# Relational graph convolution with basis weights, residual path and batch normalisation

A Trainium2 kernel in raw Bass, and a series of changes to it. Each change is traced through the code, then its result is given.

The kernel normalises the node features, forms their products with all relation matrices on the tensor engine, and stores these rows to `table` in HBM. DMA loads of the edge arrays are turned into per-tile columns by tensor-engine transposes into `mps`, and the vector engine counts its reads of them on `s_me`. A flag computed from the edge arrays then selects one of two branches on every engine: the fast one sums tiles through one-hot matmuls into rotating PSUM banks and adds each unit to a window of `acc`, while the fallback handles one tile per loop trip with gather and scatter-add and transposes the sums back through `aps`. As blocks of `acc` are complete, `sum_halves` combines their two partition halves, and the normalisation statistics are taken. Engines are ordered only by explicit semaphore counts.

## The inputs

The reference program's inputs, by name, type and shape:

~~~text
x: float32 [12500, 64]
src: int32 [200000]
dst: int32 [200000]
edge_type_64: int32 [200000]
edge_weight1: float32 [200000, 1]
L0_gnn_basis: float32 [64, 64, 64]
L0_gnn_comp: float32 [64, 64]
L0_gnn_bias: float32 [64]
L0_gnn_res_w: float32 [64, 64]
L0_gnn_res_b: float32 [64]
L0_gnn_gamma: float32 [64]
L0_gnn_beta: float32 [64]
~~~

## The kernel

This version passes the check below. Parts that the changes do not touch are left out, as marked.

~~~python
import math
from contextlib import ExitStack
import concourse.bass as bass
from concourse import mybir
F32 = mybir.dt.float32
I32 = mybir.dt.int32
BF16 = mybir.dt.bfloat16
ALU = mybir.AluOpType
ACT = mybir.ActivationFunctionType
AX = mybir.AxisListType.X
P = 128
BANK = 512
LN_EPS = 1e-5
BN_EPS = 1e-5
GT = 8
GE = GT * P
CLS = 8
NZB = 4
ZT = 4
NZS = 4
NY = 36
NOH = 20
UT = 4
NAP = 4
LAG = 2
LNT = 14
HEAD = 512
HC = 4
HB = 8
NRING = 8
HEAD_ENDS = (209, 296, 362, 418, 467, HEAD)
HEAD_NODES = (5, 6, 7, 8, 9, 9)
SUM_NODES = 256
HALF = 32
NABS = 8
NHOH = 5
NHP = 3
REL_STEP = 1
WIN_BLOCK = 12
WINS = (36, 40, 46, 50, 54, 60, 64, 68, 72, 76, 82)
WIN = max(WINS)
DONE_GROUP, DONE_NODES, DONE_STEP = 176, 9216, 5
REGS = 32
SP_EVERY, SP_FIRST, NSP = 50, 58, 3
ACT_BATCH, ACT_REST, ACT_EPI, ACT_TILES, NACT = 13, 64, 10, 9, 2
def rgcn_kernel(nc, x, src, dst, etype, weight, basis, comp, bias, res_w, res_b, gamma, beta, out):
    N, F = x.shape
    E = src.shape[0]
    R = comp.shape[0]
    NT = math.ceil(N / P)
    LAST = N - (NT - 1) * P
    NQ = NT // 2
    NCH = math.ceil(NT * P / BANK)
    NCLS = R // CLS
    NG = math.ceil(E / GE)
    LE = E - (NG - 1) * GE
    NTILES = math.ceil(E / P)
    HG = HEAD // GT
    NGZ = NG - HG
    GA, GB = math.ceil(NGZ / 2), NGZ // 2
    EH = HEAD * P
    HR = HEAD // HC
    NHB = HEAD // HB
    NHK = len(HEAD_ENDS)
    NZT = NTILES - HEAD
    NLN = NT // LNT
    assert NLN + 2 == F // CLS + 1 and NT % 2 == 0 and NT % LNT == 0 and CLS * F == BANK and F == 64 and R == 2 * HALF
    assert 64 < GB <= GA <= P and HEAD % GT == 0 and HEAD % HB == 0 and HR <= P and len(WINS) * WIN_BLOCK == NGZ
    NU = GT // UT
    units = [range(u * UT, min((u + 1) * UT, NZT)) for u in range(math.ceil(NZT / UT))]
    seq = [(HEAD + t, u, k, len(tiles)) for u, tiles in enumerate(units) for k, t in enumerate(tiles)]
    assert len(seq) == NZT
    unit_end = [n for n, (_, _, k, size) in enumerate(seq) if k == size - 1]
    act_tile_at = []
    for a in range(ACT_TILES):
        rows = (a + 1) * P
        if rows <= ACT_BATCH * NHB:
            act_tile_at.append(rows * (NZT * 0.82) / (ACT_BATCH * NHB) + 60)
        else:
            act_tile_at.append(NZT * 0.82 + (rows - ACT_BATCH * NHB) * 0.36 + 45)
    owner, queue_at, nsp, nact = {}, 0, 0, 0
    for u, tiles in enumerate(units):
        queue_at += len(tiles)
        if u >= len(units) - NU or u % NU < NU - 1:
            continue
        if nact < ACT_TILES and queue_at >= act_tile_at[nact]:
            owner[unit_end[u]] = ("act", nact)
            nact += 1
        elif queue_at >= SP_FIRST + SP_EVERY * nsp + nsp + nact:
            owner[unit_end[u]] = ("sp", nsp)
            nsp += 1
    assert nact == ACT_TILES
    tiles_of_queue = {q: [t for t in sorted(owner) if owner[t][0] == q] for q in ("sp", "act")}
    pool_tiles = [t for t in range(NZT) if t not in owner]
    pool_nth = {t: q for q, t in enumerate(pool_tiles)}
    def window(u):
        return WINS[u // (WIN_BLOCK * NU)]
    chunk_of = [sum(t >= end for end in HEAD_ENDS) for t in range(HEAD)]
    chunk_from = (0,) + HEAD_ENDS[:-1]
    METAS = ["key", "lo", "hi", ("idx", 0), ("rel", 0), ("wgt", 0), ("idx", 1), ("rel", 1), ("wgt", 1), "hstats", "zstats"]
    METAS_AT = 4
    HKEYS_AT, ZROWS_AT = 2, 3
    EPI = 2 * BANK
    NEPI = math.ceil(NT * P / EPI)
    EPI_EARLY = DONE_NODES // EPI
# ... lines 106 to 109 left out
    DUMP = NT * P
    ROWS = DUMP + P
# ... lines 112 to 120 left out
    HEAD_FROM, HEAD_UNTIL = 4, unit_end[done_unit] - 2 * NOH
# ... lines 122 to 129 left out
    table = nc.dram_tensor("z_table", [NCLS * N * CLS, F], F32)
    accd = nc.dram_tensor("acc_rows", [ROWS, F], F32)
    hd = nc.dram_tensor("head_rows", [NHB, P, HB * F], F32)
    wd = nc.dram_tensor("w_full", [P, HALF * F], F32)
    with ExitStack() as ctx:
        def sb(name, shape, dt=F32):
            return ctx.enter_context(nc.sbuf_tensor(name, shape, dt))
        def sem(name):
            return ctx.enter_context(nc.semaphore(name))
        ARENA = NT * P + SUM_NODES + 16
        NCLEAR, NSC = math.ceil(ARENA / 2048), SUM_NODES * HALF // 2048
# ... lines 141 to 153 left out
        def rest(size):
            free[0] += size
            assert free[0] <= NCH * BANK
            return rflat[:, free[0] - size:free[0]]
# ... lines 158 to 217 left out
        wdiff = sb("wdiff", [P, P])
        gdst = sb("gdst", [P, 2])
        gnum = sb("gnum", [P, 4])
        gidx = sb("gidx", [P, 1], I32)
        gsidx = sb("gsidx", [P, 1], I32)
        gy = sb("gy", [P, F])
        gyn = sb("gyn", [P, F])
        gsum = sb("gsum", [P, F])
        zps = ctx.enter_context(nc.psum_tensor("zps", [P, NZB, BANK], F32))
        aps = ctx.enter_context(nc.psum_tensor("aps", [P, 2, BANK], F32))
        mps = ctx.enter_context(nc.psum_tensor("mps", [P, 2, BANK], F32))
        mflat = mps[:, :, :].rearrange("p b n -> p (b n)")
        s_x = [sem(f"s_x{c}") for c in range(NLN)]
        s_small, s_basis = sem("s_small"), sem("s_basis")
        s_hsrc, s_hin = sem("s_hsrc"), sem("s_hin")
        s_zin = sem("s_zin")
        s_pad = sem("s_pad")
        s_cst, s_pc = sem("s_cst"), sem("s_pc")
        s_xc, s_sq, s_var, s_dev, s_ln = (sem(n) for n in ("s_xc", "s_sq", "s_var", "s_dev", "s_ln"))
# ... lines 237 to 263 left out
        AHEAD = 2
# ... lines 265 to 292 left out
        def bank_of(job):
            return zps[:, at[job] % NZB, :]
        NST = NCLS // ZT
        STORES = [(t, h) for t in range(NT) for h in range(NST)]
        zview = table[:, :].rearrange("(n r) f -> n (r f)", r=R)
        def head_due(n):
            return max(0, min(NHB, int((62 + 3.05 * n - 34) / (1.28 * HB))))
        def evac_done_of_store(n):
            return 1 + ZT * (n + 1)
        def table_landed(e):
            for k in range(NZS):
                e.wait_ge(s_zst[k], 16 * len(range(k, len(STORES), NZS)))
        def head_stored(e):
            for k in range(NRING):
                e.wait_ge(s_hst[k], 16 * len(range(k, NHB, NRING)))
        def fast_path_flag(e):
            e.wait_ge(s_flag, 1)
            return e.value_load(flag_i[0:1, 0:1], min_val=0, max_val=1)
        def fetch(e, regs, t, r, to, landed):
            ch, g = divmod(seq[t][1] // NU, GA)
            if r % REGS == 0:
                e.load(regs, last_rows[g:g + 1, ch, r:r + REGS])
            at_row = e.snap(regs[r % REGS], min_val=0, max_val=NCLS * N * CLS - 1)
            e.dma_start(to[r:r + 1, :], table[bass.ds(at_row, 1), :]).then_inc(landed, 16)
        def head_psum(t):
            return (mps[:, 0, :], mps[:, 1, :], zps[:, 0, :])[t % NHP]
        def unit_psum(u):
            return (aps[:, 0, :], aps[:, 1, :], zps[:, 1, :], zps[:, 2, :])[u % NAP]
        def halves_psum(n):
            return (zps[:, 0, :], zps[:, NZB - 1, :], mps[:, 0, :], mps[:, 1, :])[n % NZB]
        block = ctx.enter_context(nc.Block())
        @block.sync
        def _(e):
            xv = x[0:(NT - 1) * P, :].rearrange("(t p) f -> p t f", p=P)
            for c in range(NLN):
                t0, t1 = c * LNT, min((c + 1) * LNT, NT - 1)
                e.dma_start(xr[:, t0:t1, :], xv[:, t0:t1, :]).then_inc(s_x[c], 16)
            e.wait_ge(s_pad, 1)
            e.dma_start(xr[0:LAST, NT - 1, :], x[(NT - 1) * P:N, :]).then_inc(s_x[NLN - 1], 16)
            e.wait_ge(s_pad, 2)
            for arr, to in ((dst, dst_i), (src, src_i), (etype, ety_i), (weight, wgt_f)):
                g1 = EH + GA * GE
                e.dma_start(to[0:GA, 0, :], arr[EH:g1].rearrange("(g n) -> g n", n=GE)).then_inc(s_zin, 16)
                e.dma_start(to[0:64, 1, :], arr[g1:g1 + 64 * GE].rearrange("(g n) -> g n", n=GE)).then_inc(s_zin, 16)
                e.dma_start(to[64:GB - 1, 1, :], arr[g1 + 64 * GE:(NG - 1) * GE].rearrange("(g n) -> g n", n=GE)).then_inc(s_zin, 16)
                e.dma_start(to[GB - 1:GB, 1, 0:LE], arr[E - LE:E].rearrange("(g n) -> g n", n=LE)).then_inc(s_zin, 16)
                if arr is not weight:
                    e.dma_start(to[GB - 1:GB, 1, LE:GE], arr[E - (GE - LE):E].rearrange("(g n) -> g n", n=GE - LE)).then_inc(s_zin, 16)
            def store_head(b):
                e.wait_ge(s_hg[b % NRING], 16 * HB * (b // NRING + 1))
                e.dma_start(hd[b, :, :], ring[:, b % NRING, :, :].rearrange("p i f -> p (i f)")).then_inc(s_hst[b % NRING], 16)
            stored = 0
            for n, (t, h) in enumerate(STORES):
                if n == 0:
                    e.wait_ge(s_wcopy, 2 * F // CLS)
                    e.dma_start(wd[:, :], wcopy.rearrange("p r f -> p (r f)")).then_inc(s_wd, 16)
                while stored < head_due(n):
                    store_head(stored)
                    stored += 1
                e.wait_ge(s_ez, evac_done_of_store(n))
                rows = LAST if t == NT - 1 else P
                e.dma_start(zview[t * P:t * P + rows, h * ZT * BANK:(h + 1) * ZT * BANK],
                            zst[0:rows, n % NZS, :, :].rearrange("p k n -> p (k n)")).then_inc(s_zst[n % NZS], 16)
            for b in range(stored, NHB):
                store_head(b)
            flag = fast_path_flag(e)
            with e.If(flag < 1):
                e.wait_ge(s_me, len(METAS))
                head_stored(e)
                whole = E // P
                for arr, to in ((src, idx_all), (dst, rel_all[:, :].bitcast(I32)), (etype, acc_i), (weight, wgt_all)):
                    e.dma_start(to[:, 0:whole], arr[0:whole * P].rearrange("(t p) -> p t", p=P),
                                allow_slow_non_contiguous=True).then_inc(s_g["ld"], 16)
                    e.dma_start(to[0:E - whole * P, whole:whole + 1], arr[whole * P:E].rearrange("(p t) -> p t", t=1)).then_inc(s_g["ld"], 16)
                    if arr is not weight:
                        e.dma_start(to[E - whole * P:P, whole:whole + 1],
                                    arr[whole * P:whole * P + P - (E - whole * P)].rearrange("(p t) -> p t", t=1)).then_inc(s_g["ld"], 16)
                e.wait_ge(s_g["zero"], 1)
                av = accd[:, :].rearrange("(p t) f -> p (t f)", p=P)
                width = ROWS // P * F
                cuts = list(range(0, width, 2048)) + [width]
                for a, b in zip(cuts, cuts[1:]):
                    e.dma_start(av[:, a:b], zflat[:, 0:b - a]).then_inc(s_g["clr"], 16)
                e.wait_ge(s_g["add"], 16 * NTILES)
                e.wait_ge(s_g["clr"], 16 * (len(cuts) - 1))
                e.dma_start(xo, accd[0:NT * P, :].rearrange("(t p) f -> p t f", p=P)).then_inc(s_g["back"], 16)
                e.wait_ge(s_sum, 1)
            with e.Else():
                e.wait_ge(s_ez, emptied[s_ez])
                e.wait_ge(s_wd, 16)
                e.dma_start(wf.rearrange("p r f -> p (r f)"), wd[:, :]).then_inc(s_wf, 16)
# ... lines 384 to 406 left out
        def _(e):
            e.memset(ident[:, :], 0.0).then_inc(s_pc, 1)
            e.memset(stack2[:, :], 0.0).then_inc(s_pc, 1)
            e.memset(lower[:, :], 0.0).then_inc(s_pc, 1)
            e.memset(ones[:, :], 1.0)
            e.wait_ge(s_pc, 3)
            e.affine_select(out=ident[:, :], in_=ident[:, :], compare_op=ALU.not_equal, fill=1.0,
                            base=0, pattern=[[-1, P]], channel_multiplier=1).then_inc(s_cst, 1)
            e.affine_select(out=lower[:, :], in_=lower[:, :], compare_op=ALU.is_ge, fill=1.0,
                            base=0, pattern=[[1, P]], channel_multiplier=-1).then_inc(s_cst, 1)
            e.affine_select(out=stack2[:, :], in_=stack2[:, :], compare_op=ALU.not_equal, fill=1.0,
                            base=0, pattern=[[-1, F]], channel_multiplier=1).then_inc(s_pc, 1)
            e.wait_ge(s_pc, 4)
            e.affine_select(out=stack2[:, :], in_=stack2[:, :], compare_op=ALU.not_equal, fill=1.0,
                            base=-F, pattern=[[-1, F]], channel_multiplier=1).then_inc(s_cst, 1)
            e.iota(iota[:, :], [[1, max(HEAD_NODES) * HALF]], base=0, channel_multiplier=0,
                   allow_small_or_imprecise_dtypes=True).then_inc(s_cst, 1)
            e.iota(dumprow[:, :], [[1, 1]], base=DUMP, channel_multiplier=1,
                   allow_small_or_imprecise_dtypes=True).then_inc(s_cst, 1)
            e.wait_ge(s_hidx, 1)
            for t in range(HEAD):
                b, i = divmod(t, HB)
                if i == 0 and b >= NRING:
                    e.wait_ge(s_hst[b % NRING], 16 * (b // NRING))
                e.indirect_dma_start(out=ring[:, b % NRING, i, :], out_offset=None, in_=x,
                                     in_offset=bass.IndirectOffsetOnAxis(ap=idx_all[:, t:t + 1], axis=0)
                                     ).then_inc(s_hg[b % NRING], 16)
            flag = fast_path_flag(e)
            table_landed(e)
            with e.If(flag < 1):
                e.wait_ge(s_g["me"], 1)
                e.wait_ge(s_g["clr"], 16 * math.ceil(ROWS // P * F / 2048))
                with e.Fori(0, NTILES) as t:
                    e.tensor_copy(gidx[:, :], idx_all[:, bass.ds(t, 1)]).then_inc(s_g["idx"], 1)
                    e.wait_ge(s_g["idx"], t + 1)
                    e.sem_inc(s_g["go"], 1)
                    e.indirect_dma_start(out=gy[:, :], out_offset=None, in_=table[:, :],
                                         in_offset=bass.IndirectOffsetOnAxis(ap=gidx[:, :], axis=0)).then_inc(s_g["y"], 16)
                    e.wait_ge(s_g["sum"], t + 1)
                    e.sem_inc(s_g["go"], 1)
                    e.indirect_dma_start(out=accd[:, :], out_offset=bass.IndirectOffsetOnAxis(ap=gsidx[:, :], axis=0),
                                         in_=gsum[:, :], in_offset=None, compute_op=ALU.add).then_inc(s_g["add"], 16)
                    e.wait_ge(s_g["add"], t * 16 + 16)
            with e.Else():
                e.wait_ge(s_me, len(METAS))
                for q, t in enumerate(pool_tiles):
                    col = seq[t][0]
                    if q >= NY:
                        e.wait_ge(s_agg, pool_tiles[q - NY] + 1)
                    e.indirect_dma_start(out=ys[:, q % NY, :], out_offset=None, in_=table[:, :],
                                         in_offset=bass.IndirectOffsetOnAxis(ap=idx_all[:, col:col + 1], axis=0)
                                         ).then_inc(s_y[q % NY], 16)
        @block.scalar
        def _(e):
            def head_rows(arr):
                return arr[0:EH].rearrange("(p n) -> p n", p=HR)
# ... lines 463 to 473 left out
            def take(job, to, frm):
                e.wait_ge(s_pz, at[job] + 1)
                e.activation(to, frm, ACT.Copy).then_inc(s_ez, 1)
            def square(c):
                e.wait_ge(s_xc, c + 1)
                if c >= 2:
                    e.wait_ge(s_var, c - 1)
                e.activation(sq[:, c % 2, :, :], xr[:, c * LNT:(c + 1) * LNT, :], ACT.Square).then_inc(s_sq, 1)
            def deviation(c):
                e.wait_ge(s_var, c + 1)
                e.activation(mom[:, 3, c * LNT:(c + 1) * LNT], mom[:, 2, c * LNT:(c + 1) * LNT], ACT.Sqrt).then_inc(s_dev, 1)
            def first_part(n):
# ... lines 486 to 495 left out
                if kind == "w":
# ... lines 497 to 499 left out
                    e.activation(wcopy[F:P, :, o], frm[F:P, HALF:R], ACT.Copy).then_inc(s_wcopy, 1)
                e.activation(to, frm, ACT.Relu if kind == "x" else ACT.Copy).then_inc(s_p1, 1)
            def second_part(c):
                n = X0 + c
                w = min(BANK, NT * P - c * BANK)
                e.wait_ge(s_rem, n + 1)
                e.activation(xp[F:P, c, 0, 0:w], rem[F:P, n % 2, 0:w], ACT.Copy).then_inc(s_p2, 1)
# ... lines 507 to 533 left out
            products(NCH - 1)
            e.wait_ge(s_cols, 16 * 8)
            for n in range(NEPI):
                w = epi_width[n]
                e.wait_ge(s_pz, at["r", n] + 1)
                e.activation(res[:, n, 0:w], bank_of(("r", n))[:, 0:w], ACT.Relu, bias=cols[:, 1:2]).then_inc(s_ez, 1)
            def shifted(n):
                w = epi_width[n]
                e.wait_ge(s_e1, n + 1)
                e.activation(acc[:, n * EPI:n * EPI + w], halves_psum(n)[:, 0:w], ACT.Relu, bias=cols[:, 0:1]).then_inc(s_eh, 1)
            flag = fast_path_flag(e)
            with e.If(flag >= 1):
                def clear(to):
                    w = to.shape[1]
                    return e.activation(to, ones[:, 0:1].broadcast_to([P, w]), ACT.Copy, scale=0.0)
                head_stored(e)
                e.wait_ge(s_me, len(METAS))
                for a in range(0, ARENA, 2048):
                    clear(acc[:, a:min(a + 2048, ARENA)]).then_inc(s_acc, 1)
                table_landed(e)
                for a in range(0, SUM_NODES * HALF, 2048):
# ... lines 555 to 558 left out
                def fetch_rows(count):
                    for n in range(fetched_rows[0], min(fetched_rows[0] + count, ACT_TILES * P)):
                        a, r = divmod(n, P)
                        if r == 0 and a >= NACT:
                            e.wait_ge(s_agg, tiles_of_queue["act"][a - NACT] + 1)
                        fetch(e, regs, tiles_of_queue["act"][a], r, act_rows[:, a % NACT, :], s_act[a % NACT])
                        fetched_rows[0] = n + 1
                for kind, n, *_ in sums:
                    if kind == "centre":
# ... lines 568 to 571 left out
                        e.wait_ge(s_hsq, n + 1)
                        e.activation(hs[:, n % 2, :, :], hs[:, n % 2, :, :], ACT.Relu).then_inc(s_hrelu, 1)
                    elif kind == "spread":
                        e.wait_ge(s_hvar, n + 1)
                        e.activation(hm[:, n % 2, 2, :], hm[:, n % 2, 1, :], ACT.Sqrt).then_inc(s_hdev, 1)
                    elif kind == "factor":
                        e.wait_ge(s_hrelu, n + 1)
                        e.wait_ge(s_hw, n + 1)
                        for i in range(HB):
                            t = n * HB + i
                            if t >= NABS:
                                e.wait_ge(s_hagg, t - NABS + 1)
                            e.activation(ab[:, t % NABS, 0, :], hs[:, n % 2, i, :], ACT.Identity, scale=hw[:, n % 2, i, 0:1])
                            e.activation(ab[:, t % NABS, 1, :], hs[:, n % 2, i, :], ACT.Identity,
# ... lines 586 to 611 left out
        def _(e):
            steps = {s_dv: 0, s_tail: 0, s_g["fix"]: 0}
            def link(ins, s=s_dv):
                steps[s] += 1
                ins.then_inc(s, 1)
                e.wait_ge(s, steps[s])
# ... lines 618 to 621 left out
            def take_head(to_all):
                return e.tensor_copy(to_all[:, 0:HEAD].rearrange("p (g i) -> p i g", i=HC),
                                     mflat[:, 0:HC * P].rearrange("p (i g) -> p i g", i=HC)[:, :, 0:HR])
            def centre(c):
                t0, t1 = c * LNT, (c + 1) * LNT
                e.wait_ge(s_x[c], 32 if c == NLN - 1 else 16)
                link(e.tensor_reduce(mom[:, 0, t0:t1], xr[:, t0:t1, :], AX, ALU.add))
                link(e.tensor_scalar(mom[:, 1, t0:t1], mom[:, 0, t0:t1], 1.0 / F, None, ALU.mult))
                e.tensor_tensor(xr[:, t0:t1, :], xr[:, t0:t1, :],
                                mom[:, 1, t0:t1].unsqueeze(2).broadcast_to([P, LNT, F]), ALU.subtract).then_inc(s_xc, 1)
            def variance(c):
                t0, t1 = c * LNT, (c + 1) * LNT
                e.wait_ge(s_sq, c + 1)
                link(e.tensor_reduce(mom[:, 2, t0:t1], sq[:, c % 2, :, :], AX, ALU.add))
                e.tensor_scalar(mom[:, 2, t0:t1], mom[:, 2, t0:t1], 1.0 / F, LN_EPS, ALU.mult, ALU.add).then_inc(s_var, 1)
            def scale(c):
                t0, t1 = c * LNT, (c + 1) * LNT
                e.wait_ge(s_dev, c + 1)
                e.reciprocal(mom[:, 3, t0:t1], mom[:, 3, t0:t1]).then_inc(s_ln, 1)
# ... lines 641 to 679 left out
            def stats_of_head():
                e.tensor_copy(base_h.rearrange("p (g i) -> p i g", i=HC),
                              mps[0:1, 0, 0:HC * P].rearrange("p (i g) -> p i g", i=HC)[:, :, 0:HR])
                e.tensor_copy(span_h.rearrange("p (g i) -> p i g", i=HC),
                              mps[0:1, 1, 0:HC * P].rearrange("p (i g) -> p i g", i=HC)[:, :, 0:HR]).then_inc(s_me, 1)
                link(e.engine_nop())
                for k, (a, b) in enumerate(zip(chunk_from, HEAD_ENDS)):
# ... lines 687 to 695 left out
            def stats_of_groups():
# ... lines 697 to 699 left out
                e.tensor_reduce(spans, mps[0:1, 1, 0:NU * NGZ].rearrange("p (h k g) -> p h k g", h=NU, g=WIN_BLOCK),
                                AX, ALU.max).then_inc(s_me, 1)
                e.wait_ge(s_me, len(METAS))
                e.tensor_reduce(flag_f[:, 0:1], base_i[:, done_unit + 1:NGZ * NU], AX, ALU.min)
                for k, w in enumerate(WINS):
# ... lines 705 to 710 left out
            def tiles_of(a):
                return a[0:HR, :].rearrange("p (c n) -> p c n", c=HC)
            def base_of_tiles():
                return hspan[0:HR, 0, :].unsqueeze(2).broadcast_to([HR, HC, P])
# ... lines 715 to 721 left out
                link(e.scalar_tensor_tensor(out=hkey_f[0:HR, :], in0=hkey_f[0:HR, :], scalar=float(HALF), in1=hmod_i[0:HR, :],
                                            op0=ALU.mult, op1=ALU.add))
                link(e.tensor_scalar(hmask_f[0:HR, :], hety_i[0:HR, :], float(HALF), None, ALU.is_ge))
                link(e.tensor_tensor(hhi_f[0:HR, :], hlo_f[0:HR, :], hmask_f[0:HR, :], ALU.mult))
                e.tensor_tensor(hlo_f[0:HR, :], hlo_f[0:HR, :], hhi_f[0:HR, :], ALU.subtract).then_inc(s_met, 1)
            def rows_of_table(ch, g):
                def parts(a):
                    return a[0:g, ch, :].rearrange("p (h n) -> p h n", h=NU)
                low, high, span = (gstat[0:g, ch, k, :] for k in range(3))
                e.wait_ge(s_zin, 16 * 19)
                e.tensor_reduce(low, parts(dst_i), AX, ALU.min)
                e.scalar_tensor_tensor(out=last_rows[0:g, ch, :], in0=src_i[0:g, ch, GE - P:GE], scalar=float(R),
                                       in1=ety_i[0:g, ch, GE - P:GE], op0=ALU.mult, op1=ALU.add)
                link(e.tensor_reduce(high, parts(dst_i), AX, ALU.max))
                e.tensor_tensor(parts(rel_f), parts(dst_i), low.unsqueeze(2).broadcast_to([g, NU, UT * P]), ALU.subtract)
                e.tensor_tensor(span, high, low, ALU.subtract)
                e.scalar_tensor_tensor(out=idx_f[0:g, ch, :], in0=src_i[0:g, ch, :], scalar=float(R),
                                       in1=ety_i[0:g, ch, :], op0=ALU.mult, op1=ALU.add).then_inc(s_met, 1)
            def take_meta(n):
                what = METAS[n]
# ... lines 742 to 746 left out
                elif n < 3:
                    take_head({"key": rel_all, "lo": wgt_all, "hi": hi_all}[what]).then_inc(s_me, 1)
                else:
                    to_all = {"idx": idx_all, "rel": rel_all, "wgt": wgt_all}[what[0]]
                    c0, g = HEAD + what[1] * GA * GT, (GA, GB)[what[1]]
                    e.tensor_copy(to_all[:, c0:c0 + g * GT].rearrange("p (g i) -> p i g", i=GT),
                                  mflat.rearrange("p (i g) -> p i g", i=GT)[:, :, 0:g]).then_inc(s_me, 1)
            for kind, *n in order:
                if kind == "norm":
# ... lines 756 to 777 left out
            def moments(n):
                w = epi_width[n]
                y = acc[:, n * EPI:n * EPI + w]
                e.wait_ge(s_eh, n + 1)
                e.tensor_tensor(y, y, res[:, n, 0:w], ALU.add).then_inc(s_ey, 1)
                e.wait_ge(s_ey, n + 1)
                if n < NEPI - 1:
                    e.bn_stats(bst[:, n, :], y).then_inc(s_bst, 1)
                else:
                    e.bn_stats(bst[0:F, n, :], y[0:F, :])
                    e.bn_stats(bst[F:P, n, :], y[F:P, 0:w - (P - LAST)]).then_inc(s_bst, 1)
            flag = fast_path_flag(e)
            with e.If(flag < 1):
# ... lines 791 to 793 left out
                link(e.scalar_tensor_tensor(out=idx_all[:, 0:NTILES], in0=idx_all[:, 0:NTILES], scalar=float(R),
                                            in1=acc_i[:, 0:NTILES], op0=ALU.mult, op1=ALU.add), s_g["fix"])
                e.memset(acc[:, :], 0.0).then_inc(s_g["me"], 1)
                table_landed(e)
                e.memset(zflat[:, 0:2048], 0.0).then_inc(s_g["zero"], 1)
                e.wait_ge(s_g["me"], 1)
                with e.Fori(0, NTILES) as t:
# ... lines 801 to 804 left out
                    e.wait_ge(s_g["row"], t + 1)
                    e.tensor_scalar(geq[:, :], mps[:, 0, 0:P], gdst[:, 0:1], None, ALU.is_equal).then_inc(s_g["mul"], 1)
                    e.tensor_tensor(gnum[:, 1:2], dumprow[:, :], gdst[:, 0:1], ALU.subtract)
                    e.wait_ge(s_g["mul"], t * 4 + 2)
# ... lines 809 to 818 left out
                    e.wait_ge(s_g["mm"], t + 1)
                    e.tensor_copy(gsum[:, :], mps[:, 1, 0:F]).then_inc(s_g["sum"], 1)
                for q in range(NQ):
                    e.wait_ge(s_g["tp"], q + 1)
                    e.tensor_copy(acc[0:F, 2 * q * P:(2 * q + 1) * P], aps[0:F, q % 2, 0:P])
                    e.tensor_copy(acc[F:P, (2 * q + 1) * P:(2 * q + 2) * P], aps[F:P, q % 2, 0:P]).then_inc(s_g["back"], 1)
                e.engine_nop().then_inc(s_sum, 1)
                for n in range(EPI_EARLY):
                    moments(n)
            with e.Else():
                regs = [[e.alloc_register(f"off{k}_{i}") for i in range(HB)] for k in range(2)]
                bases = [e.alloc_register(f"base{k}") for k in range(GT)]
                added, heads = [0], []
                def add_up(u):
                    added[0] += 1
                    if u % GT == 0:
                        e.load(bases, base_i[0:1, u:u + GT])
                    base = e.snap(bases[u % GT], min_val=0, max_val=N - 1)
                    e.wait_ge(s_agg, unit_end[u] + 1)
                    e.wait_ge(s_acc, u + NCLEAR)
                    win = acc[:, bass.ds(base, window(u))]
                    e.tensor_tensor(win, win, unit_psum(u)[:, 0:window(u)], ALU.add).then_inc(s_acc, 1)
                def add_head(t):
                    b, i = divmod(t, HB)
                    w = HEAD_NODES[chunk_of[t]] * HALF
                    off = e.snap(regs[b % 2][i], min_val=0, max_val=SUM_NODES * HALF - w)
                    e.wait_ge(s_hagg, t + 1)
                    e.wait_ge(s_hadd, t)
                    e.wait_ge(s_flush, NSC * (chunk_of[t] + 1))
                    win = sacc[:, bass.ds(off, w)]
                    e.tensor_tensor(win, win, head_psum(t)[:, 0:w], ALU.add).then_inc(s_hadd, 1)
                for kind, t, *_ in sums:
                    if kind == "tile":
                        col, u, k, size = seq[t]
                        w = window(u)
                        if t >= NOH:
                            e.wait_ge(s_agg, t - NOH + 1)
                        e.tensor_scalar(oh[:, t % NOH, 0:w], iota[:, 0:w], rel_all[:, col:col + 1], wgt_all[:, col:col + 1],
                                        ALU.is_equal, ALU.mult).then_inc(s_oh, 1)
                        if k == size - 1 and u >= LAG:
                            add_up(u - LAG)
                        if t - NOH - 1 in epi_after:
                            moments(epi_after.index(t - NOH - 1))
                    elif kind == "centre":
                        b = t
                        rows = hs[:, b % 2, :, :]
                        e.load(regs[b % 2], off_i[0:1, b * HB:(b + 1) * HB])
                        e.wait_ge(s_hld[b % 2], 16 * (b // 2 + 1))
                        link(e.tensor_reduce(hm[:, b % 2, 0, :], rows, AX, ALU.add), s_tail)
                        link(e.tensor_scalar(hm[:, b % 2, 0, :], hm[:, b % 2, 0, :], 1.0 / F, None, ALU.mult), s_tail)
                        e.tensor_tensor(rows, rows, hm[:, b % 2, 0, :].unsqueeze(2).broadcast_to([P, HB, F]),
                                        ALU.subtract).then_inc(s_hc, 1)
                    elif kind == "spread":
                        e.wait_ge(s_hsq, t + 1)
                        link(e.tensor_reduce(hm[:, t % 2, 1, :], hsq[:, :, :], AX, ALU.add), s_tail)
                        e.tensor_scalar(hm[:, t % 2, 1, :], hm[:, t % 2, 1, :], 1.0 / F, LN_EPS, ALU.mult, ALU.add).then_inc(s_hvar, 1)
                    elif kind == "factor":
                        e.wait_ge(s_hdev, t + 1)
# ... lines 877 to 891 left out
                    elif kind == "flush":
                        base = e.value_load(chunk_i[0:1, t:t + 1], min_val=0, max_val=N - 1)
                        e.wait_ge(s_rel, t + 1)
                        e.wait_ge(s_acc, NCLEAR + added[0])
                        win = acc[0:F, bass.ds(base, SUM_NODES)]
                        e.tensor_tensor(win, win, zps[0:F, NZB - 1, 0:SUM_NODES], ALU.add).then_inc(s_hout, 1)
                        e.wait_ge(s_hout, t + 1)
                for u in range(len(units) - LAG, len(units)):
                    add_up(u)
                e.wait_ge(s_acc, len(units) + NCLEAR)
                e.engine_nop().then_inc(s_sum, 1)
            for n in range(EPI_EARLY, NEPI):
# ... lines 904 to 934 left out
        def _(e):
            def transpose(to, frm, k):
                return e.matmul(to, lhsT=frm, rhs=ident[0:k, 0:k], is_transpose=True, start=True, stop=True)
            def bank(job):
                if at[job] >= NZB:
                    e.wait_ge(*nth[jobs[at[job] - NZB]])
                return bank_of(job)
            def head_tiles(frm):
                for i in range(HC):
                    last = transpose(mflat[:, i * P:i * P + HR], frm[0:HR, i * P:(i + 1) * P], HR)
                return last
# ... lines 946 to 961 left out
            def transposed_x(c):
                b = bank(("x", c))
                t0, t1 = c * BANK // P, min((c + 1) * BANK // P, NT)
                e.wait_ge(s_dup, c + 1)
                for t in range(t0, t1):
                    last = transpose(b[:, (t - t0) * P:(t - t0 + 1) * P],
                                     xdup[:, c % 2, t - t0, :, :].rearrange("p a f -> p (a f)"), P)
                last.then_inc(s_pz, 1)
            def three_parts(to, stationary, moving):
                for a, (px, pw) in enumerate(((0, 0), (0, 1), (1, 2))):
                    last = e.matmul(to, lhsT=stationary(px, pw), rhs=moving(px, pw), start=(a == 0), stop=(a == 2))
                return last
            def product(c, t):
                b = bank(("z", c, t))
                ch, n0 = divmod(t * P, BANK)
                if c == 0 and n0 == 0:
                    e.wait_ge(s_xo, ch + 1)
                    e.wait_ge(s_p2, X0 + ch + 1)
                three_parts(b, lambda px, pw: xp[:, ch, px, n0:n0 + P],
                            lambda px, pw: wp[:, pw, c * CLS:(c + 1) * CLS, :].rearrange("p r f -> p (r f)")).then_inc(s_pz, 1)
            def residual(c):
                b = bank(("r", c))
                for ch in range(2 * c, min(2 * c + 2, NCH)):
                    tiles = min(BANK, NT * P - ch * BANK) // P
                    for h in range(2):
                        last = three_parts(
                            b[h * F:(h + 1) * F, (ch - 2 * c) * 2 * P:(ch - 2 * c) * 2 * P + tiles // 2 * P],
                            lambda px, pw: wp[:, pw, R, :],
                            lambda px, pw: xp[:, ch, px, 0:tiles * P].rearrange("p (t a n) -> p t a n", a=2, n=P)[:, :, h, :])
                last.then_inc(s_pz, 1)
            def meta(n):
                what = METAS[n]
                if n:
                    e.wait_ge(s_me, n)
                if what == "hstats":
                    for k in range(2):
                        for i in range(HC):
                            last = transpose(mps[0:1, k, i * P:i * P + HR], hspan[0:HR, k, i:i + 1], HR)
                    last.then_inc(s_mt, 1)
                elif what == "zstats":
                    for k, b in ((0, 0), (2, 1)):
                        for h in range(NU):
                            transpose(mps[0:1, b, h * NGZ:h * NGZ + GA], gstat[0:GA, 0, k, h:h + 1], GA)
                            last = transpose(mps[0:1, b, h * NGZ + GA:(h + 1) * NGZ], gstat[0:GB, 1, k, h:h + 1], GB)
                    last.then_inc(s_mt, 1)
                elif n < 3:
                    e.wait_ge(s_met, 1)
                    head_tiles({"key": hkey_f, "lo": hlo_f, "hi": hhi_f}[what]).then_inc(s_mt, 1)
                else:
# ... lines 1011 to 1013 left out
                    for i in range(GT):
                        last = transpose(mflat[:, i * P:i * P + g], frm[0:g, ch, i * P:(i + 1) * P], g)
                    last.then_inc(s_mt, 1)
            for c in range(NCH + AHEAD):
                if c < NCH:
# ... lines 1019 to 1021 left out
                if c >= AHEAD:
                    for t in range((c - AHEAD) * 4, min((c - AHEAD + 1) * 4, NT)):
                        for r in range(NCLS):
                            product(r, t)
            for n in range(NEPI):
                residual(n)
            def sum_halves(n):
                if n == 0:
                    e.wait_ge(s_ez, emptied[s_ez])
                    e.wait_ge(s_me, len(METAS))
                if n >= NZB:
                    e.wait_ge(s_eh, n - NZB + 1)
                w = epi_width[n]
                both = acc[:, n * EPI:n * EPI + 2 * w].rearrange("p (t a n) -> p t a n", a=2, n=P)
                for h in range(2):
                    last = e.matmul(halves_psum(n)[h * F:(h + 1) * F, 0:w], lhsT=stack2[:, :], rhs=both[:, :, h, :],
                                    start=True, stop=True)
                last.then_inc(s_e1, 1)
            flag = fast_path_flag(e)
            with e.If(flag < 1):
                e.wait_ge(s_g["me"], 1)
                with e.Fori(0, NTILES) as t:
                    e.wait_ge(s_g["bcast"], t + 1)
                    transpose(mps[:, 0, 0:P], gdstb[:, :], P).then_inc(s_g["row"], 1)
                    e.wait_ge(s_g["tc"], t + 1)
                    e.matmul(mps[:, 1, 0:F], lhsT=geq[:, :], rhs=gyn[:, :], start=True, stop=True).then_inc(s_g["mm"], 1)
                e.wait_ge(s_g["back"], 16)
                for q in range(NQ):
                    if q >= 2:
                        e.wait_ge(s_g["back"], 16 + q - 1)
                    transpose(aps[:, q % 2, 0:P], xo[:, 2 * q:2 * q + 2, :].rearrange("p t f -> p (t f)"), P).then_inc(s_g["tp"], 1)
                e.wait_ge(s_sum, 1)
                for n in range(EPI_EARLY):
                    sum_halves(n)
            with e.Else():
                by_relation = sacc.rearrange("p (n r) -> p r n", r=HALF)
                e.wait_ge(s_ez, emptied[s_ez])
                for kind, t, *r in sums:
                    if kind == "tile":
                        _, u, k, size = seq[t]
                        if k == 0 and u >= NAP:
                            e.wait_ge(s_acc, u - NAP + 1 + NCLEAR)
                        if t in pool_nth:
                            q = pool_nth[t]
                            e.wait_ge(s_y[q % NY], 16 * (q // NY + 1))
                            rows = ys[:, q % NY, :]
                        elif owner[t][0] == "sp":
                            j = owner[t][1]
                            e.wait_ge(s_sp[j % NSP], 16 * P * (j // NSP + 1))
                            rows = sp_rows[:, j % NSP, :]
                        else:
                            j = owner[t][1]
                            e.wait_ge(s_act[j % NACT], 16 * P * (j // NACT + 1))
                            rows = act_rows[:, j % NACT, :]
                        e.wait_ge(s_oh, t + 1)
                        h, w = (k % 2) * F, window(u)
                        e.matmul(unit_psum(u)[h:h + F, 0:w], lhsT=rows, rhs=oh[:, t % NOH, 0:w],
                                 start=(k < 2), stop=(k >= size - 2)).then_inc(s_agg, 1)
                        if t in epi_after:
                            if t == epi_after[0]:
                                e.wait_ge(s_acc, done_unit + 1 + NCLEAR)
                                e.wait_ge(s_hout, NHK)
                            sum_halves(epi_after.index(t))
                    elif kind == "head":
                        w = HEAD_NODES[chunk_of[t]] * HALF
                        e.wait_ge(s_hab, t + 1)
                        e.wait_ge(s_hoh, t + 1)
                        if t >= NHP:
                            e.wait_ge(s_hadd, t - NHP + 1)
                        e.matmul(head_psum(t)[:, 0:w], lhsT=ab[:, t % NABS, :, :].rearrange("p a f -> p (a f)"),
                                 rhs=hoh[:, t % NHOH, 0:w], start=True, stop=True).then_inc(s_hagg, 1)
                    elif kind == "relations":
                        if r[0] == 0:
                            e.wait_ge(s_wf, 16)
                            e.wait_ge(s_hadd, HEAD_ENDS[t])
                            if t:
                                e.wait_ge(s_hout, t)
                        for q in range(r[0], r[0] + REL_STEP):
                            last = e.matmul(zps[0:F, NZB - 1, 0:SUM_NODES], lhsT=wf[:, q, :], rhs=by_relation[:, q, :],
                                            start=(q == 0), stop=(q == HALF - 1))
                        if r[0] + REL_STEP == HALF:
                            last.then_inc(s_rel, 1)
            e.wait_ge(s_sum, 1)
            for n in range(EPI_EARLY, NEPI):
                sum_halves(n)
            e.wait_ge(s_st, 1)
            e.matmul(mps[:, 0, 0:2], lhsT=wmean[:, :], rhs=halves[:, :], start=True, stop=True)
            e.matmul(mps[:, 0, 2:3], lhsT=wdiff[:, :], rhs=halves[:, 0:1], start=True, stop=True).then_inc(s_st, 1)
            for n, w in enumerate(epi_width):
                e.wait_ge(s_sc, n + 1)
                if n >= NZB:
                    e.wait_ge(s_oc, n - NZB + 1)
                for q in range(w // P):
                    last = transpose(zps[:, n % NZB, q * P:(q + 1) * P], acc[:, n * EPI + q * P:n * EPI + (q + 1) * P], P)
                last.then_inc(s_o, 1)
_INS = ["x", "src", "dst", "edge_type_64", "edge_weight1", "L0_gnn_basis", "L0_gnn_comp", "L0_gnn_bias",
        "L0_gnn_res_w", "L0_gnn_res_b", "L0_gnn_gamma", "L0_gnn_beta"]
def kernel(**inputs):
# ... lines 1120 to 1124 left out
    for name in _INS:
# ... lines 1126 to 1129 left out
        args.append(nc.dram_tensor(f"in_{name}", a.shape, mybir.dt.from_np(a.dtype), kind="ExternalInput").ap())
    shape = inputs["x"].shape
    args.append(nc.dram_tensor("out_x", shape, F32, kind="ExternalOutput").ap())
# ... lines 1133 to 1136 left out
~~~

## The check

Each version is built for the chip and then run in the instruction-level simulator with its race detector on. The run must end, and the outputs must be finite and agree with the reference within bounds. A version can fail by a data race (a PSUM bank conflict among them), a semaphore race, a deadlock, NaN or inf, wrong values, a read of memory that it has not written, or a refusal by the build. The simulator fills memory that was never written with NaN and refuses most reads of bytes that still belong to an earlier tile.

## Change 1, to the kernel above

~~~diff
--- before.py
+++ after.py
@@ -65,6 +65,7 @@
     NZT = NTILES - HEAD
     NLN = NT // LNT
     assert NLN + 2 == F // CLS + 1 and NT % 2 == 0 and NT % LNT == 0 and CLS * F == BANK and F == 64 and R == 2 * HALF
+    assert LE < UT * P and 2 * UT * P == GE
     assert 64 < GB <= GA <= P and HEAD % GT == 0 and HEAD % HB == 0 and HR <= P and len(WINS) * WIN_BLOCK == NGZ
     NU = GT // UT
     units = [range(u * UT, min((u + 1) * UT, NZT)) for u in range(math.ceil(NZT / UT))]
@@ -337,7 +338,8 @@
                 e.dma_start(to[64:GB - 1, 1, :], arr[g1 + 64 * GE:(NG - 1) * GE].rearrange("(g n) -> g n", n=GE)).then_inc(s_zin, 16)
                 e.dma_start(to[GB - 1:GB, 1, 0:LE], arr[E - LE:E].rearrange("(g n) -> g n", n=LE)).then_inc(s_zin, 16)
                 if arr is not weight:
-                    e.dma_start(to[GB - 1:GB, 1, LE:GE], arr[E - (GE - LE):E].rearrange("(g n) -> g n", n=GE - LE)).then_inc(s_zin, 16)
+                    for a, b in ((LE, UT * P), (UT * P, GE)):
+                        e.dma_start(to[GB - 1:GB, 1, a:b], arr[E - (b - a):E].rearrange("(g n) -> g n", n=b - a)).then_inc(s_zin, 16)
             def store_head(b):
                 e.wait_ge(s_hg[b % NRING], 16 * HB * (b // NRING + 1))
                 e.dma_start(hd[b, :, :], ring[:, b % NRING, :, :].rearrange("p i f -> p (i f)")).then_inc(s_hst[b % NRING], 16)
@@ -728,7 +730,7 @@
                 def parts(a):
                     return a[0:g, ch, :].rearrange("p (h n) -> p h n", h=NU)
                 low, high, span = (gstat[0:g, ch, k, :] for k in range(3))
-                e.wait_ge(s_zin, 16 * 19)
+                e.wait_ge(s_zin, 16 * 22)
                 e.tensor_reduce(low, parts(dst_i), AX, ALU.min)
                 e.scalar_tensor_tensor(out=last_rows[0:g, ch, :], in0=src_i[0:g, ch, GE - P:GE], scalar=float(R),
                                        in1=ety_i[0:g, ch, GE - P:GE], op0=ALU.mult, op1=ALU.add)
~~~

The change splits the DMA that pads the last group's `dst_i`, `src_i` and `ety_i` columns into one per unit half, each filled from the end of the array, and raises the `s_zin` wait to match. Two things are to be checked: whether `16 * 22` equals the total of all increments `s_zin` receives, and whether the two padded ranges together cover `LE` to `GE` with in-range edges.

The loop on the sync queue runs over `dst`, `src`, `etype` and `weight`. Each array issues four loads that add 16 to `s_zin`, which makes 16 DMAs. The block under `if arr is not weight:` now issues two DMAs for each of three arrays, 6 more. The sum is 22 DMAs, and `e.wait_ge(s_zin, 16 * 22)` asks for all of it. Since the wait equals the total, it opens only when every DMA has posted its full 16, so no part of `dst_i`, `src_i` or `ety_i` is still in flight.

`UT * P` is 512 and `GE` is 1024, and the new `assert` admits only `LE < UT * P`. The pairs are therefore columns `LE` to 512 and 512 to 1024, adjacent and nonempty. Their sources, the last 512 - `LE` and the last 512 edges, match in length and lie inside the array. `parts` cuts the row at 512, so both reductions read written columns holding real node numbers, and `low` bounds every `dst_i` in its half. `last_rows` reads columns 896 to 1024, inside the second range.

Verdict: it passes the check.

Result: the version passed the check.

## Change 2, to the kernel above

~~~diff
--- before.py
+++ after.py
@@ -34,7 +34,7 @@
 HALF = 32
 NABS = 8
 NHOH = 5
-NHP = 3
+NHP = 4
 REL_STEP = 1
 WIN_BLOCK = 12
 WINS = (36, 40, 46, 50, 54, 60, 64, 68, 72, 76, 82)
@@ -75,13 +75,13 @@
     for a in range(ACT_TILES):
         rows = (a + 1) * P
         if rows <= ACT_BATCH * NHB:
-            act_tile_at.append(rows * (NZT * 0.82) / (ACT_BATCH * NHB) + 60)
+            act_tile_at.append(rows * (NZT * 0.82) / (ACT_BATCH * NHB) + 40)
         else:
-            act_tile_at.append(NZT * 0.82 + (rows - ACT_BATCH * NHB) * 0.36 + 45)
+            act_tile_at.append(NZT * 0.82 + (rows - ACT_BATCH * NHB) * 0.36 + 40)
     owner, queue_at, nsp, nact = {}, 0, 0, 0
     for u, tiles in enumerate(units):
         queue_at += len(tiles)
-        if u >= len(units) - NU or u % NU < NU - 1:
+        if u >= len(units) - 2 * NU or u % NU < NU - 1:
             continue
         if nact < ACT_TILES and queue_at >= act_tile_at[nact]:
             owner[unit_end[u]] = ("act", nact)
@@ -224,7 +224,7 @@
         gyn = sb("gyn", [P, F])
         gsum = sb("gsum", [P, F])
         zps = ctx.enter_context(nc.psum_tensor("zps", [P, NZB, BANK], F32))
-        aps = ctx.enter_context(nc.psum_tensor("aps", [P, 2, BANK], F32))
+        aps = ctx.enter_context(nc.psum_tensor("aps", [P, NAP, 2 * BANK // NAP], F32))
         mps = ctx.enter_context(nc.psum_tensor("mps", [P, 2, BANK], F32))
         mflat = mps[:, :, :].rearrange("p b n -> p (b n)")
         s_x = [sem(f"s_x{c}") for c in range(NLN)]
@@ -315,11 +315,7 @@
             at_row = e.snap(regs[r % REGS], min_val=0, max_val=NCLS * N * CLS - 1)
             e.dma_start(to[r:r + 1, :], table[bass.ds(at_row, 1), :]).then_inc(landed, 16)
         def head_psum(t):
-            return (mps[:, 0, :], mps[:, 1, :], zps[:, 0, :])[t % NHP]
-        def unit_psum(u):
-            return (aps[:, 0, :], aps[:, 1, :], zps[:, 1, :], zps[:, 2, :])[u % NAP]
-        def halves_psum(n):
-            return (zps[:, 0, :], zps[:, NZB - 1, :], mps[:, 0, :], mps[:, 1, :])[n % NZB]
+            return (mps[:, 0, :], mps[:, 1, :], zps[:, 0, :], zps[:, 1, :])[t % NHP]
         block = ctx.enter_context(nc.Block())
         @block.sync
         def _(e):
@@ -540,7 +536,7 @@
             def shifted(n):
                 w = epi_width[n]
                 e.wait_ge(s_e1, n + 1)
-                e.activation(acc[:, n * EPI:n * EPI + w], halves_psum(n)[:, 0:w], ACT.Relu, bias=cols[:, 0:1]).then_inc(s_eh, 1)
+                e.activation(acc[:, n * EPI:n * EPI + w], zps[:, n % NZB, 0:w], ACT.Relu, bias=cols[:, 0:1]).then_inc(s_eh, 1)
             flag = fast_path_flag(e)
             with e.If(flag >= 1):
                 def clear(to):
@@ -837,7 +833,7 @@
                     e.wait_ge(s_agg, unit_end[u] + 1)
                     e.wait_ge(s_acc, u + NCLEAR)
                     win = acc[:, bass.ds(base, window(u))]
-                    e.tensor_tensor(win, win, unit_psum(u)[:, 0:window(u)], ALU.add).then_inc(s_acc, 1)
+                    e.tensor_tensor(win, win, aps[:, u % NAP, 0:window(u)], ALU.add).then_inc(s_acc, 1)
                 def add_head(t):
                     b, i = divmod(t, HB)
                     w = HEAD_NODES[chunk_of[t]] * HALF
@@ -1028,13 +1024,12 @@
             def sum_halves(n):
                 if n == 0:
                     e.wait_ge(s_ez, emptied[s_ez])
-                    e.wait_ge(s_me, len(METAS))
                 if n >= NZB:
                     e.wait_ge(s_eh, n - NZB + 1)
                 w = epi_width[n]
                 both = acc[:, n * EPI:n * EPI + 2 * w].rearrange("p (t a n) -> p t a n", a=2, n=P)
                 for h in range(2):
-                    last = e.matmul(halves_psum(n)[h * F:(h + 1) * F, 0:w], lhsT=stack2[:, :], rhs=both[:, :, h, :],
+                    last = e.matmul(zps[h * F:(h + 1) * F, n % NZB, 0:w], lhsT=stack2[:, :], rhs=both[:, :, h, :],
                                     start=True, stop=True)
                 last.then_inc(s_e1, 1)
             flag = fast_path_flag(e)
@@ -1055,7 +1050,6 @@
                     sum_halves(n)
             with e.Else():
                 by_relation = sacc.rearrange("p (n r) -> p r n", r=HALF)
-                e.wait_ge(s_ez, emptied[s_ez])
                 for kind, t, *r in sums:
                     if kind == "tile":
                         _, u, k, size = seq[t]
@@ -1075,7 +1069,7 @@
                             rows = act_rows[:, j % NACT, :]
                         e.wait_ge(s_oh, t + 1)
                         h, w = (k % 2) * F, window(u)
-                        e.matmul(unit_psum(u)[h:h + F, 0:w], lhsT=rows, rhs=oh[:, t % NOH, 0:w],
+                        e.matmul(aps[h:h + F, u % NAP, 0:w], lhsT=rows, rhs=oh[:, t % NOH, 0:w],
                                  start=(k < 2), stop=(k >= size - 2)).then_inc(s_agg, 1)
                         if t in epi_after:
                             if t == epi_after[0]:
@@ -1086,6 +1080,8 @@
                         w = HEAD_NODES[chunk_of[t]] * HALF
                         e.wait_ge(s_hab, t + 1)
                         e.wait_ge(s_hoh, t + 1)
+                        if t == 0:
+                            e.wait_ge(s_ez, emptied[s_ez])
                         if t >= NHP:
                             e.wait_ge(s_hadd, t - NHP + 1)
                         e.matmul(head_psum(t)[:, 0:w], lhsT=ab[:, t % NABS, :, :].rearrange("p a f -> p (a f)"),
~~~

The change packs four unit slots into the two banks of `aps`, rotates head products over four banks, puts the halves in `zps`, shifts tile ownership and moves or drops waits. Two things are to be checked: whether units sharing an `aps` bank keep their sums intact until `add_up` reads them, and whether every earlier use of a `zps` bank has ended before `head_psum` or `sum_halves` writes it.

`aps` held two slots of `BANK` = 512 floats, one bank each. `[P, NAP, 2 * BANK // NAP]` makes four slots of 256, so slots 0 and 1 share one 2 KiB bank. In the fast branch `add_up(u)` waits for `unit_end[u] + 1` matmuls, while unit u + 1 does not wait for that addition. For even u the tensor engine may write the bank being read.

The fallback still indexes `aps[:, q % 2, 0:P]`. Its wait stands under `if q >= 2:`, so transposes 0 and 1 issue with nothing between them. Transpose 0 raises `s_g["tp"]` to 1, which releases the vector engine's copy from slot 0; transpose 1 then writes slot 1 of that same bank. The Trainium skill's PSUM page counts this as a collision even on disjoint columns. The flag selects one branch, so a run meets one of these races.

For `zps`, head 0 and `sum_halves(0)` each wait on `emptied[s_ez]`, and in the fast branch the early halves also follow `e.wait_ge(s_hout, NHK)`. The unordered access is in `aps`.

Verdict: it fails with a data race.

Result: the version failed with a data race.

~~~text
PsumBankConflict: PSUM bank conflict (core 0): DVE READ(aps) and the earlier PE WRITE(aps) both use PSUM bank 4, partitions 0-31, and nothing orders them: the earlier instruction is PE instruction #5938 and engine DVE is only synchronized with PE instructions through #5937. Two engines may not access one 2048-byte PSUM bank within the same 32-partition quadrant at the same time, reads included and whether or not their bytes overlap (here partitions 0-127 on PE and 0-63 on DVE): the bank is one single-ported RAM per partition and the hardware does not arbitrate. On trn2 the NEFF runs to completion and NRT reports TRAINIUM_NC_ERROR_TYPE_PSUM_COLLISION (NRT_EXEC_COMPLETED_WITH_ERR, code 1004), a colliding read can return corrupted data and a colliding Activation or DVE write is mostly dropped; measured for every pairing of a PE write, an Activation read or write and a DVE read or write in one block, clean across quadrants and across banks. Order the two with a semaphore wait, or put them on different banks. (neuron-cc's scheduler fences such pairs, in a pass concourse does not run; Tile serializes the accesses to each PSUM bank.)
[cut]
~~~

## Change 3, to the kernel above

This one passes the check and is taken as given; later changes start from it.

~~~diff
--- before.py
+++ after.py
@@ -75,13 +75,13 @@
     for a in range(ACT_TILES):
         rows = (a + 1) * P
         if rows <= ACT_BATCH * NHB:
-            act_tile_at.append(rows * (NZT * 0.82) / (ACT_BATCH * NHB) + 60)
+            act_tile_at.append(rows * (NZT * 0.82) / (ACT_BATCH * NHB) + 40)
         else:
-            act_tile_at.append(NZT * 0.82 + (rows - ACT_BATCH * NHB) * 0.36 + 45)
+            act_tile_at.append(NZT * 0.82 + (rows - ACT_BATCH * NHB) * 0.36 + 40)
     owner, queue_at, nsp, nact = {}, 0, 0, 0
     for u, tiles in enumerate(units):
         queue_at += len(tiles)
-        if u >= len(units) - NU or u % NU < NU - 1:
+        if u >= len(units) - 2 * NU or u % NU < NU - 1:
             continue
         if nact < ACT_TILES and queue_at >= act_tile_at[nact]:
             owner[unit_end[u]] = ("act", nact)
@@ -1028,7 +1028,6 @@
             def sum_halves(n):
                 if n == 0:
                     e.wait_ge(s_ez, emptied[s_ez])
-                    e.wait_ge(s_me, len(METAS))
                 if n >= NZB:
                     e.wait_ge(s_eh, n - NZB + 1)
                 w = epi_width[n]
~~~

## Change 4, on top of change 3

~~~diff
--- before.py
+++ after.py
@@ -1028,6 +1028,7 @@
             def sum_halves(n):
                 if n == 0:
                     e.wait_ge(s_ez, emptied[s_ez])
+                    e.wait_ge(s_me, len(METAS))
                 if n >= NZB:
                     e.wait_ge(s_eh, n - NZB + 1)
                 w = epi_width[n]
~~~

The change adds a wait for `s_me` to reach `len(METAS)` before the first matmul of `sum_halves`. Two things are to be checked: whether `s_me` reaches that count on both paths without work the tensor engine issues later, and whether all metadata reads of `mps` are ordered before `halves_psum` hands its banks to `sum_halves`.

`METAS` has 11 entries. `take_meta` adds one to `s_me` for three head entries and six group entries, and `stats_of_head` and `stats_of_groups` add one each, 11 in all. In the fallback the sync engine passes `e.wait_ge(s_me, len(METAS))` before it issues the load of `xo` that adds 16 to `s_g["back"]`, and the tensor engine waits for that 16 ahead of its transposes and of `sum_halves`. In the fast branch the first call follows `e.wait_ge(s_acc, done_unit + 1 + NCLEAR)`, and the first `NCLEAR` counts come from `clear`, behind the scalar engine's own `s_me` wait. On both paths the count stands before the new line is reached, so it cannot block.

`halves_psum` gives `zps` banks to n = 0 and 1, and `mps` banks to n = 2 and 3. The wait sits at n = 0, ahead of both in program order. The increments ride on vector instructions that read `mps`. Later readers are closed too: head additions by `e.wait_ge(s_hout, NHK)`, fallback reads by `e.wait_ge(s_sum, 1)`.

Verdict: it passes the check.

Result: the version passed the check.
